# A change to a kernel

A Trainium2 kernel in Tile. Each change is traced through the code before it is run; then its result is given, and at the end why.

## The inputs

From the reference program:

~~~python
kernel_name = 'mk_conv_seq_d4_conv_nchw512_0ebaa5'
~~~

The reference program's inputs, by name, type and shape:

~~~text
x: float32 [8, 512, 32, 32]
L0_conv_gn_scale: float32 [512]
L0_conv_gn_bias: float32 [512]
L0_conv_qkv_w: float32 [1536, 512]
L0_conv_qkv_b: float32 [1536]
L0_conv_proj_w: float32 [512, 512]
L0_conv_proj_b: float32 [512]
L0_conv_inl_w: float32 [512, 512]
L0_conv_inl_b: float32 [512]
L1_conv_Wq: float32 [64, 512]
L1_conv_bq: float32 [64]
L1_conv_Wk: float32 [64, 512]
L1_conv_bk: float32 [64]
L1_conv_Wv: float32 [512, 512]
L1_conv_bv: float32 [512]
L2_conv_bias: float32 [512]
L2_conv_up_filter: float32 [12]
L2_conv_down_filter: float32 [12]
L3_conv_router_w: float32 [8, 512]
L3_conv_router_b: float32 [8]
L3_conv_w1: float32 [8, 128, 512, 1, 1]
L3_conv_w2: float32 [8, 128, 128, 3, 3]
L3_conv_w3: float32 [8, 512, 128, 1, 1]
L3_conv_g1: float32 [128]
L3_conv_b1: float32 [128]
L3_conv_m1: float32 [128]
L3_conv_v1: float32 [128]
L3_conv_g2: float32 [128]
L3_conv_b2: float32 [128]
L3_conv_m2: float32 [128]
L3_conv_v2: float32 [128]
L3_conv_g3: float32 [512]
L3_conv_b3: float32 [512]
L3_conv_m3: float32 [512]
L3_conv_v3: float32 [512]
~~~

## The kernel

This version passes the check below. Parts that the changes do not touch are left out, as marked.

~~~python
from contextlib import ExitStack, nullcontext
import concourse.bass as bass
import concourse.tile as tile
from concourse import mybir
from concourse.bass import ts
from concourse.masks import make_identity
from concourse._compat import with_exitstack
F32 = mybir.dt.float32
BF16 = mybir.dt.bfloat16
AF = mybir.ActivationFunctionType
ALU = mybir.AluOpType
AX = mybir.AxisListType
PSUM = bass.MemoryType.PSUM
DRAM = bass.MemoryType.DRAM
P = 128
B, C, H, W = 8, 512, 32, 32
S = H * W
CC = C // P
SC = S // P
HALF = 512
NH = 8
HD = C // NH
NE = 8
NTAP = 12
SQRT2 = 2.0 ** 0.5
UR, UC = 8, 16
IR, IC = 9, 14
OR, OC = 9, 14
EDGE = 3
NT = 8
QR = C // 2
WX = 2 * C + 9 * P
WU = 2 * C + 12 * P
PARTS = ("A11", "A12", "-A22", "S1", "S2", "S3", "S4")
BOUND = 1e20
def tile_conv_sequence(tc: tile.TileContext, a: dict, out: bass.AP):
    redo = tile_sequence(tc, a, out, False)
    with tc.If(redo > 0):
        tile_sequence(tc, a, out, True)
@with_exitstack
def tile_sequence(ctx: ExitStack, tc: tile.TileContext, a: dict, out: bass.AP, shifted: bool):
    nc = tc.nc
    run = "s" if shifted else "u"
    const = ctx.enter_context(tc.tile_pool(name=f"const_{run}", bufs=1))
    big = ctx.enter_context(tc.tile_pool(name=f"big_{run}", bufs=7))
    work = ctx.enter_context(tc.tile_pool(name=f"work_{run}", bufs=2))
    small = ctx.enter_context(tc.tile_pool(name=f"small_{run}", bufs=4))
    spill = ctx.enter_context(tc.tile_pool(name=f"spill_{run}", bufs=1, space=DRAM))
    ps_sc = ctx.enter_context(tc.tile_pool(name=f"ps_sc_{run}", bufs=2, space=PSUM))
    ps_tp = ctx.enter_context(tc.tile_pool(name=f"ps_tp_{run}", bufs=2, space=PSUM))
    ps_mm = ctx.enter_context(tc.tile_pool(name=f"ps_mm_{run}", bufs=2, space=PSUM))
    def big_tile(name, shape):
        return big.tile(shape, F32, tag="big", name=name)
    def bank(pool=None, name="mm"):
        pool = pool or ps_mm
        return pool.tile([P, HALF], F32, tag="bank", name=name)
    def tmp(name, n=HALF):
        if n == HALF:
            return work.tile([P, n], F32, tag="half", name=name, bufs=2)
        return work.tile([P, n], F32, tag="tmp", name=name, bufs=6)
    def sums(name):
        return work.tile([P, S], F32, tag="sums", name=name, bufs=2)
    def load_x(b):
        t = big_tile(f"x_{b}", [P, CC, S])
        for cc in range(CC):
            nc.sync.dma_start(t[:, cc, :], a["x"][b, ts(cc, P), :])
        return t
    x_next = load_x(0)
    ident = const.tile([P, P], F32, name="ident")
    make_identity(nc, ident)
    group_mean = const.tile([P, P], F32, name="group_mean")
# ... lines 72 to 74 left out
    eps = const.tile([P, 1], F32, name="eps")
    nc.vector.memset(eps, 1e-5)
    def load_const(key, pool=const):
        t = pool.tile(list(a[key].shape), F32, name=key, bufs=1)
        nc.gpsimd.dma_start(t, a[key])
        return t
    gn_scale, gn_bias = load_const("gn_scale"), load_const("gn_bias")
    qkv_b, inl_b, proj_b = load_const("qkv_b"), load_const("inl_b"), load_const("proj_b")
    ones = const.tile([P, P], F32, name="ones")
    nc.vector.memset(ones, 1.0)
    seen = const.tile([P, HALF], F32, name="seen")
    nc.vector.memset(seen, 0.0)
    NG = 2 * CC
    seen_sums = const.tile([P, B, 2 * NG], F32, name="seen_sums")
    nc.vector.memset(seen_sums, 0.0)
    v_row = const.tile([P, C], F32, name="v_row")
    qk1_b = const.tile([P, 1], F32, name="qk1_b")
    nc.gpsimd.dma_start(qk1_b[0:HD, :], a["bq"])
    nc.gpsimd.dma_start(qk1_b[HD:P, :], a["bk"])
    row_bias = const.tile([P, C], F32, name="row_bias")
    bias2 = tmp("bias2")
    up_op = const.tile([P, UR * UC], F32, name="up_op")
    up_left_op = const.tile([P, UR * UC], F32, name="up_left_op")
    dn_op = const.tile([P, OR * OC], F32, name="dn_op")
    up63_op = const.tile([P, P], F32, name="up63_op")
    nc.vector.memset(up63_op, 0.0)
    dn63_op = const.tile([P, 3 * W], F32, name="dn63_op")
    def layer2_constants():
# ... lines 103 to 105 left out
        def scratch(name, n):
            used[0] += n
            assert used[0] <= S, used
            return setup[:, used[0] - n : used[0]]
# ... lines 110 to 117 left out
        }
        for name, (pattern, base, per_partition) in counts.items():
            t = counts[name] = scratch(name, pattern[1])
            nc.gpsimd.iota(
                t, [pattern], base=base, channel_multiplier=per_partition,
                allow_small_or_imprecise_dtypes=True,
            )
        taps_up, taps_dn = scratch("taps_up", NTAP), scratch("taps_dn", NTAP)
        nc.gpsimd.dma_start(taps_up, a["up_filter"].partition_broadcast(P))
        nc.gpsimd.dma_start(taps_dn, a["down_filter"].partition_broadcast(P))
        nc.vector.tensor_scalar_mul(taps_up, taps_up, 2.0)
        def wide(t, n):
            return t.unsqueeze(1).to_broadcast([P, n, NTAP])
        def placed(name, idx, taps):
            n = idx.shape[1]
            t = scratch(f"placed_{name}", n)
            at = apart[:, 0 : n * NTAP].rearrange("p (n k) -> p n k", k=NTAP)
            nc.vector.tensor_tensor(
                at, idx.unsqueeze(2).to_broadcast([P, n, NTAP]), wide(tap, n), ALU.is_equal
            )
            nc.vector.tensor_tensor(at, at, wide(taps, n), ALU.mult)
            nc.vector.tensor_reduce(t, at, AX.X, ALU.add)
            return t
        tap, part = counts["tap"], counts["part"]
        def rows_of(name, width):
            row = scratch(f"row_{name}", 1)
            first = counts[f"first_{name}"]
            nc.vector.tensor_scalar(first, first, part, None, ALU.is_le)
            nc.vector.tensor_reduce(row, first, AX.X, ALU.add)
            col = scratch(f"col_{name}", 1)
            nc.vector.scalar_tensor_tensor(col, row, float(-width), part, ALU.mult, ALU.add)
            return row, col
        def tap_index(name, mul, by):
            t = counts[name]
            add = scratch(f"add_{name}", 1)
            nc.vector.tensor_scalar_mul(add, by, float(mul))
            nc.vector.tensor_scalar_add(t, t, add)
            return t
        def outer(op, rows, cols):
            nr, ncol = rows.shape[1], cols.shape[1]
            nc.vector.tensor_tensor(
                op.rearrange("p (r c) -> p r c", c=ncol),
                rows.unsqueeze(2).to_broadcast([P, nr, ncol]),
                cols.unsqueeze(1).to_broadcast([P, nr, ncol]),
                ALU.mult,
            )
        yield
        in_c, in_r = rows_of("in", IR)
        indices = {name: tap_index(name, -2, in_r) for name in ("ur",)}
        indices |= {name: tap_index(name, -2, in_c) for name in ("uc", "ucl")}
        yield
        up_rr, up_cc = rows_of("up", UC)
        indices |= {"dr": tap_index("dr", 1, up_rr), "dc": tap_index("dc", -1, up_cc)}
        yield
        in_c, in_r = rows_of("in63", 3)
        indices |= {
            "ur63": tap_index("ur63", -2, in_r), "uc63": tap_index("uc63", -2, in_c),
            "dr63": counts["dr63"], "dc63": tap_index("dc63", -1, part),
        }
        yield
        rows = {}
        for op, row, col, taps in (
            (up_op, "ur", "uc", taps_up), (up_left_op, "ur", "ucl", taps_up),
            (dn_op, "dr", "dc", taps_dn), (up63_op[:, 0 : 2 * W], "ur63", "uc63", taps_up),
            (dn63_op, "dr63", "dc63", taps_dn),
        ):
            if row not in rows:
                rows[row] = placed(row, indices[row], taps)
                yield
            cols = placed(col, indices[col], taps)
            outer(op, rows[row], cols)
            yield
    ypad = [
        spill.tile([(H + 5) * W, C], F32, name=f"ypad_{run}_{i}", tag=f"ypad_{i}") for i in range(2)
    ]
    rim0 = tmp("rim0")
    nc.gpsimd.memset(rim0, 0.0)
    def late_loads():
        nc.sync.dma_start(v_row, a["v_b"].partition_broadcast(P))
        nc.sync.dma_start(row_bias, a["bv"].partition_broadcast(P))
        nc.sync.dma_start(bias2, a["bias"].partition_broadcast(P))
        for t in ypad:
            nc.sync.dma_start(t[0 : 3 * W], rim0[0 : 3 * W])
            nc.sync.dma_start(t[(H + 3) * W :], rim0[0 : 2 * W])
    pooled = const.tile([P, CC, B], F32, name="pooled")
    router_w = const.tile([P, CC, NE], F32, name="router_w")
    router_b = const.tile([P, NE], F32, name="router_b")
    rw = const.tile([P, B, NE], F32, name="rw")
    mixed = [spill.tile([P, WX], F32, name=f"mixed_{run}_{b}", tag=f"mixed_{b}") for b in range(B)]
    def route(b):
        mean = small.tile([P, CC], F32, tag="mean", bufs=1, name=f"mean_{b}")
        nc.vector.tensor_scalar_mul(mean, pooled[:, :, b], 1.0 / S)
        ps = bank(ps_tp, f"router_{b}")
        for cc in range(CC):
            nc.tensor.matmul(
                ps[:, 0:NE], mean[:, cc : cc + 1].to_broadcast([P, P]), router_w[:, cc, :],
                start=(cc == 0), stop=(cc == CC - 1),
            )
        nc.vector.tensor_add(rw[:, b, :], ps[:, 0:NE], router_b)
        nc.scalar.activation(rw[:, b, :], rw[:, b, :], AF.Sigmoid)
    def premix(b):
        half = NE // 2
        read = big_tile(f"experts_{b}", [P, 2, NE, QR])
        pieces = [(at, min(QR, WX - at)) for at in range(0, WX, QR)]
        views, made = {}, {}
        def load(i):
            at, n = pieces[i]
            if i % 3 < 2:
                views[i] = [read[:, i % 3, ts(h, half), 0:n] for h in range(2)]
                nc.sync.dma_start(read[:, i % 3, :, 0:n], a["experts"][:, :, at : at + n])
                return
            views[i] = [
                sums(f"experts_{b}_{i}_{h}").rearrange("p (e n) -> p e n", e=half)[:, :, 0:n]
                for h in range(2)
            ]
            for h in range(2):
                nc.sync.dma_start(views[i][h], a["experts"][:, ts(h, half), at : at + n])
        for i in range(3):
            load(i)
        yield
        for i, (at, n) in enumerate(pieces):
            lo, hi = views.pop(i)
            def scaled(e):
                for h, t in enumerate((lo, hi)):
                    which = e + half * h
                    nc.scalar.activation(
                        t[:, e, :], t[:, e, :], AF.Copy, scale=rw[:, b, which : which + 1]
                    )
            def added(dst, x, y):
                nc.gpsimd.tensor_add(dst, x, y)
            if i % 2 == 0:
                acc = tmp(f"mix_{b}_{i}")
            dst = acc[:, (i % 2) * QR : (i % 2) * QR + n]
            scaled(0)
            scaled(1)
            added(lo[:, 0:2, :], lo[:, 0:2, :], hi[:, 0:2, :])
            scaled(2)
            added(lo[:, 2, :], lo[:, 2, :], hi[:, 2, :])
            added(lo[:, 0, :], lo[:, 0, :], lo[:, 2, :])
            scaled(3)
            added(lo[:, 3, :], lo[:, 3, :], hi[:, 3, :])
            added(lo[:, 1, :], lo[:, 1, :], lo[:, 3, :])
            added(dst, lo[:, 0, :], lo[:, 1, :])
            if i % 2 == 1 or i == len(pieces) - 1:
                first = at + n - (i % 2 * QR + n)
                nc.gpsimd.dma_start(mixed[b][:, first : at + n], acc[:, 0 : at + n - first])
            if i + 3 < len(pieces):
                load(i + 3)
            yield
    spilled = [spill.tile([C, S], F32, name=f"spill_{run}_{b}", tag=f"spill_{b}") for b in range(B)]
    def row_shifts(name, q, k, dst):
        neg_max = small.tile([P, SC], F32, tag="neg_max", name=f"neg_max_{name}")
        for ic in range(SC):
            ps = ps_sc.tile([P, S], F32, tag="scores", name=f"rows_{name}_{ic}")
            for h in range(2):
                nc.tensor.matmul(
                    ps[:, ts(h, HALF)], q[h][:, ts(ic, P)], k[h], start=True, stop=True
                )
            nc.vector.tensor_reduce(neg_max[:, ic : ic + 1], ps, AX.X, ALU.max, negate=True)
        ps = ps_sc.tile([P, S], F32, tag="scores", name=f"shift_{name}")
        for ic in range(SC):
            nc.tensor.transpose(ps[0:1, ts(ic, P)], neg_max[:, ic : ic + 1], ident)
        for d in dst:
            nc.vector.tensor_copy(d, ps[0:1, :])
    def scores_T(ps, k, q, shift):
        for r in range(2):
            nc.tensor.matmul(ps[r], k[r], q[r], start=True, stop=(shift is None))
        if shift is not None:
            for r in range(2):
                nc.tensor.matmul(
                    ps[r], ones[HD * r : HD * r + 1, :], shift[r], start=False, stop=True
                )
    def channel_stats(b, x):
        stats = sums(f"stats_{b}")[:, 0 : CC * 2 * 6].rearrange(
            "p (c h s) -> p c h s", c=CC, h=2
        )
        mv = small.tile([P, CC, 2], F32, tag="mv", bufs=2, name=f"mv_{b}")
        for cc in range(CC):
            for h in range(2):
                nc.vector.bn_stats(stats[:, cc, h, :], x[:, cc, ts(h, HALF)])
            nc.vector.bn_aggr(mv[:, cc, :], stats[:, cc, :, :].rearrange("p h s -> p (h s)"))
        return mv
    def norm_factors(b, mv):
        mean_c, var_c = mv[:, :, 0], mv[:, :, 1]
        ps = bank(ps_tp, f"gn_mean_{b}")
        nc.tensor.matmul(ps[:, 0:CC], group_mean, mean_c, start=True, stop=True)
        mean = small.tile([P, CC], F32, tag="gmean", bufs=2, name=f"gmean_{b}")
        nc.vector.tensor_copy(mean, ps[:, 0:CC])
        dev = small.tile([P, CC], F32, tag="gdev", bufs=2, name=f"gdev_{b}")
        nc.vector.tensor_sub(dev, mean_c, mean)
        nc.vector.tensor_mul(dev, dev, dev)
        nc.vector.tensor_add(dev, dev, var_c)
        ps = bank(ps_tp, f"gn_var_{b}")
        nc.tensor.matmul(ps[:, 0:CC], group_mean, dev, start=True, stop=True)
        mul = small.tile([P, CC], F32, tag="gmul", bufs=2, name=f"gmul_{b}")
        nc.scalar.activation(mul, ps[:, 0:CC], AF.Sqrt, bias=eps)
        nc.vector.reciprocal(mul, mul)
        nc.vector.tensor_mul(mul, mul, gn_scale)
        add = small.tile([P, CC], F32, tag="gadd", bufs=2, name=f"gadd_{b}")
        nc.vector.tensor_mul(add, mean, mul)
        nc.vector.tensor_sub(add, gn_bias, add)
        return mul, add
    def group_norm(b, x, mul, add):
        h = big_tile(f"h_{b}", [P, CC, S])
        for cc in range(CC):
            nc.vector.tensor_scalar(
                h[:, cc, :], x[:, cc, :], mul[:, cc : cc + 1], add[:, cc : cc + 1],
                ALU.mult, ALU.add,
            )
        return h
    def project(ps, w, col, src, sh):
        for cc in range(CC):
            nc.tensor.matmul(
                ps, w[:, cc, col : col + P], src[:, cc, ts(sh, HALF)],
                start=(cc == 0), stop=(cc == CC - 1),
            )
    stored = {
        key: spill.tile([P, len(PARTS), 2, QR], F32, name=f"stored_{run}_{key}", tag=f"w_{key}")
        for key in ("q", "k", "v", "inl", "proj", "v1")
    }
    def weight(key, b):
        if not b:
            return weight_sums(key, *weight_quarters(key, tmp(f"raw_{key}", S)))
        t = wpool.tile([P, len(PARTS), 2, QR], F32, tag="w", name=f"w_{key}_{b}", bufs=3)
        nc.sync.dma_start(t, stored[key])
        return t
    def weight_quarters(key, raw):
        t = wpool.tile([P, len(PARTS), 2, QR], F32, tag="w", name=f"w_{key}_0", bufs=3)
        src = a["qkv_wT"][:, "qkv".index(key) * C :] if key in "qkv" else a[key + "_wT"]
        raw = raw.rearrange("p (a cc o) -> p a cc o", a=2, o=QR)
        a21, a22 = raw[:, 0], raw[:, 1]
        for dst, i, j in ((t[:, 0], 0, 0), (t[:, 1], 0, 1), (a21, 1, 0), (a22, 1, 1)):
            nc.sync.dma_start(
                dst, src[j * QR : j * QR + QR, i * QR : i * QR + QR].rearrange(
                    "(cc p) o -> p cc o", p=P
                )
            )
        return t, a21, a22
    def weight_sums(key, t, a21, a22, held=None):
        if held is not None:
            for i in (3, 5, 2):
                nc.gpsimd.tensor_copy(t[:, i, 0, 0:1], held)
        nc.gpsimd.tensor_add(t[:, 3], a21, a22)
        nc.gpsimd.tensor_sub(t[:, 4], t[:, 3], t[:, 0])
        nc.gpsimd.tensor_sub(t[:, 5], t[:, 0], a21)
        nc.gpsimd.tensor_sub(t[:, 6], t[:, 1], t[:, 4])
        nc.gpsimd.tensor_scalar(t[:, 2], a22, -1.0, None, ALU.mult)
        nc.gpsimd.dma_start(stored[key], t)
        return t
    def first_sums(t, a21, a22, held):
        nc.vector.tensor_copy(t[:, 3, 0, 0:1], held)
        nc.vector.tensor_add(t[:, 3], a21, a22)
        nc.vector.tensor_sub(t[:, 4], t[:, 3], t[:, 0])
    def first_rest(t, a21, a22):
        nc.vector.tensor_copy(t[:, 5, 0, 0:1], t[:, 4, 0, 0:1])
        nc.vector.tensor_sub(t[:, 5], t[:, 0], a21)
        nc.scalar.mul(t[:, 2], a22, -1.0)
        nc.vector.tensor_sub(t[:, 6], t[:, 1], t[:, 4])
        nc.gpsimd.dma_start(stored["q"], t)
        return t
    def sum_tiles(name):
        made = big_tile(f"T_{name}", [P, 8, HALF])
        at = ((0, 1), (7, 2), (6, 3), (5, 4))
        return [[made[:, i, :] for i in pair] for pair in at]
    def quarter_sum(t, src, cc, which):
        b11, b12 = src[:, cc, 0:HALF], src[:, cc, HALF:S]
        b21, b22 = src[:, cc + 2, 0:HALF], src[:, cc + 2, HALF:S]
        operands = ((b12, b11), (b22, t[0][cc]), (b22, b12), (t[1][cc], b21))
        for i in which:
            nc.vector.tensor_sub(t[i][cc], *operands[i])
    def quarter_sums(name, src):
        t = sum_tiles(name)
        for cc in range(2):
            quarter_sum(t, src, cc, range(4))
        return t
    def product(name, wt, src, sums_of, made, rows=False, within=None):
        banks = {"A": [bank(name=f"{name}_A{u}") for u in range(2)]}
        for key in "XY":
            two = ps_sc.tile([P, S], F32, tag="scores", name=f"{name}_{key}")
# ... lines 397 to 403 left out
        for what, key, part, data in order:
            part = wt[:, PARTS.index(part)]
            if isinstance(data, int):
                data = sums_of[data]
            else:
                data = [data[:, cc] for cc in range(2)]
            opens = what in ("P1", "U2", "C22")
            steps = [(u, s, cc) for u in range(2) for s in range(2 if rows else 1) for cc in range(2)]
            if within is not None and what == "U2":
                steps.sort(key=lambda step: step[2])
            for u, s, cc in steps:
                ps = banks[key][u]
                if rows:
                    at = (2 * u + s) * P
                    dst, lhs, rhs = ps[:, ts(s, QR)], data[cc][:, at : at + P], part[:, cc]
                else:
                    dst, lhs, rhs = ps, part[:, cc, ts(u, P)], data[cc]
                nc.tensor.matmul(
                    dst, lhs, rhs, start=(opens and s == 0 and cc == 0),
                    stop=(cc == 1 and s == rows), skip_group_check=True,
                )
                if within is not None and what == "P1" and (u, cc) == (0, 1):
                    within()
            for u in range(2):
                made(what, u, banks[key][u])
            yield
    def all_of(gen):
        for _ in gen:
            pass
    def pair_tmp(name):
        t = tmp(name, S)
        return [t[:, ts(u, HALF)] for u in range(2)]
    def channels(name, dst, bias):
        keep = {}
        def made(what, u, ps):
# ... lines 439 to 446 left out
            elif what in ("U2", "U3"):
                nc.vector.tensor_add(keep[what][u], ps, keep["P1"][u])
            else:
                at, add, term = {
                    "C22": (dst[:, u + 2, second], hi, "U3"),
# ... lines 452 to 456 left out
    def positions(name, dst, row=None):
        keep = {}
        def made(what, u, ps):
            def at(half, cols):
                return dst[:, 4 * half + 2 * u : 4 * half + 2 * u + 2, ts(cols, QR)]
            def two(t):
                return t.rearrange("p (s o) -> p s o", o=QR)
            def wide(cols):
                return row[:, ts(cols, QR)].unsqueeze(1).to_broadcast([P, 2, QR])
# ... lines 466 to 470 left out
            first = two(keep["P1"][u])
            second = first if row is None else two(keep["P1+"][u])
            if what == "P1":
                if row is None:
                    nc.scalar.copy(first, ps)
                else:
                    nc.vector.tensor_add(first, ps, wide(0))
                    nc.vector.tensor_add(second, ps, wide(1))
            elif what == "C11":
                if row is None:
                    nc.scalar.copy(at(0, 0), ps)
                else:
                    nc.vector.tensor_add(at(0, 0), ps, wide(0))
            elif what in ("U2", "U3"):
                nc.vector.tensor_add(two(keep[what][u]), ps, first if what == "U2" else second)
            else:
                to, term = {
                    "C22": (at(1, 1), two(keep["U3"][u])),
# ... lines 489 to 493 left out
    def inner_step(name, hf):
        keep = {}
        def step(t, c, half):
            dst = hf[:, c, ts(half, HALF)]
            nc.vector.scalar_tensor_tensor(dst, t, 0.1, dst, ALU.mult, ALU.add)
        def tanh(t, ps, c):
            nc.scalar.activation(t, ps, AF.Tanh, bias=inl_b[:, c : c + 1])
        def made(what, u, ps):
# ... lines 502 to 508 left out
            elif what in ("U2", "U3"):
                nc.vector.tensor_add(keep[what][u], ps, keep["P1"][u])
            else:
                term, c = {"C22": ("U3", u + 2), "C21": ("P1", u + 2), "C12": ("U2", u)}[what]
                t = keep[term][u]
# ... lines 514 to 521 left out
    def residual(name, x):
        keep = {}
        def made(what, u, ps):
# ... lines 525 to 536 left out
            if add is None:
                nc.vector.tensor_add(dst, ps, dst)
            else:
                nc.vector.scalar_tensor_tensor(dst, ps, add, dst, ALU.add, ALU.add)
            t = keep["P1"][u]
# ... lines 542 to 549 left out
    def layer0(b, x, norm, w):
# ... lines 551 to 554 left out
        if b == 0:
            w["q"] = first_rest(*held["q"])
            for key in "kv":
                w[key] = weight_sums(key, *held[key], t[3][1][:, 0:1])
        fixed = tc.manual_schedule(engines={mybir.EngineType.Activation, mybir.EngineType.SP}) if b else nullcontext()
        with fixed:
            q = big_tile(f"q_{b}", [P, CC, S])
            parts = product(f"q_{b}", w["q"], h, t, channels(f"q_{b}", q, qkv_b[:, 0:CC]))
            for _ in range(2):
                next(parts)
            mixing = iter(())
            if b:
                mixing = premix(b - 1)
                next(mixing)
                route(b - 1)
            for _ in range(2):
                next(mixing, None)
            all_of(parts)
            if b == 0:
# ... lines 574 to 579 left out
            for _ in range(2):
                next(parts)
            early = small.tile([P, 1], F32, tag="early", bufs=1, name=f"early_{b}")
            tc.keep_in_program_order(nc.scalar.activation(early, eps, AF.Exp))
            for _ in range(3):
                next(mixing, None)
            all_of(parts)
            w["proj"] = weight("proj", b)
            for _ in range(2):
                next(mixing, None)
            v = big_tile(f"v_{b}", [P, SC, C])
            parts = product(f"v_{b}", w["v"], h, t, positions(f"v_{b}", v, v_row), rows=True)
            next(parts)
            all_of(mixing)
            all_of(parts)
            w["v1"] = weight("v1", b)
# ... lines 596 to 609 left out
        def scores(t):
# ... lines 611 to 615 left out
            else:
                pair = ps_sc.tile([P, S], F32, tag="scores", name=f"scores_{b}_{t}")
                ps = [pair[:, ts(r, HALF)] for r in range(2)]
            for r in range(2):
                for c in range(2):
                    nc.tensor.matmul(
                        ps[r][rows[c]],
                        k[rows[r], oc, jc * P + c * HD : jc * P + c * HD + HD],
                        q[rows[r], oc, ts(sh, HALF)],
                        start=True, stop=(shifts is None),
                    )
            if shifts is not None:
                for r in range(2):
                    for c in range(2):
                        nc.tensor.matmul(
                            ps[r][rows[c]], ones[HD * r : HD * r + 1, 0:HD],
                            shifts[HD * r : HD * r + 1, oc, ts(sh, HALF)],
                            start=False, stop=True,
                        )
            e = tmp(f"e_{b}_{t}", S)
            if apart:
                for r in range(2):
                    nc.scalar.activation(e[:, ts(r, HALF)], ps[r], AF.Exp, scale=HD ** -0.5)
            else:
                nc.scalar.activation(e, pair, AF.Exp, scale=HD ** -0.5)
            exps[t] = e
# ... lines 642 to 651 left out
        def weighted(t):
# ... lines 653 to 665 left out
            if jc == SC - 1:
                part = tmp(f"part_{b}_{g}", HALF)
                nc.scalar.copy(part, avs[g][0])
                nc.vector.tensor_add(hf[:, oc, ts(sh, HALF)], avs[g][1], part)
        def totalled(g):
            acc, ps = accs.pop(g), avs.pop(g)[0]
            for r in range(2):
                nc.tensor.matmul(
                    ps[rows[r]], ones[:, 0:HD], acc[:, ts(r, HALF)], start=True, stop=True
                )
            totals[g] = ps
            copies[g] = tmp(f"inv_{b}_{g}", HALF)
        def inverse(g, part):
            at = ts(part, QR)
            nc.vector.reciprocal(copies[g][:, at], totals[g][:, at])
        def scaled(g):
            oc, sh = groups[g]
            dst = hf[:, oc, ts(sh, HALF)]
            nc.vector.tensor_mul(dst, dst, copies[g])
        def copied(g):
            inv = copies.pop(g)
            nc.scalar.activation(
                inv, inv, AF.Copy, accum_out=seen_sums[:, b, NG + g : NG + g + 1]
            )
        def closing(g, at):
            if at == 0:
                totalled(g)
                inverse(g, 0)
            elif at == 1:
                inverse(g, 1)
            elif at == 2:
                scaled(g)
            elif at == 5:
                copied(g)
        lag, steps, last_g = 2, len(groups) * SC, len(groups) - 1
        totals = {}
        engines = mybir.EngineType
        with tc.manual_schedule(engines={engines.PE, engines.DVE, engines.Activation}):
            for i in range(steps + lag):
                if i < steps:
# ... lines 706 to 713 left out
            def last_total():
                quarter_sum(t_hf, hf, 0, (0, 1))
                for at in range(3):
                    closing(last_g, at)
                quarter_sum(t_hf, hf, 1, (0, 1))
                quarter_sum(t_hf, hf, 0, (2, 3))
                quarter_sum(t_hf, hf, 1, (2, 3))
# ... lines 721 to 723 left out
            for _ in range(2):
                next(inner)
            copied(last_g)
        operators = layer2_constants() if b == 0 else iter(())
        next(operators, None)
        all_of(inner)
        for it in (1, 2):
# ... lines 731 to 733 left out
            for i, _ in enumerate(parts):
                for _ in range(2 if i < 4 else 0):
                    next(operators, None)
        all_of(operators)
        if b + 1 < B:
# ... lines 739 to 743 left out
    def layer1(b, x, w, midway):
# ... lines 745 to 748 left out
        v = big_tile(f"v1_{b}", [P, SC, C])
        values = product(f"v1_{b}", w["v1"], x, t_x, positions(f"v1_{b}", v), rows=True)
        next(values)
        for sh in range(2):
            ps = bank(ps_tp, name=f"qk1_{b}_{sh}")
            project(ps, w["qk1"], 0, x, sh)
            keys = ps[HD:P, :].rearrange("d (p r j) -> d p r j", r=2, j=P)
            for r in range(2):
                dst = k[rows[r], 2 * sh : 2 * sh + 2, :]
                if r == 0:
                    nc.vector.tensor_scalar_add(q[rows[r], ts(sh, HALF)], ps[0:HD, :], qk1_b[0:HD, :])
                    nc.vector.tensor_scalar_add(dst, keys[:, :, r, :], qk1_b[HD:P, :])
                else:
                    nc.scalar.activation(
                        q[rows[r], ts(sh, HALF)], ps[0:HD, :], AF.Identity, bias=qk1_b[0:HD, :]
# ... lines 764 to 776 left out
        inv = small.tile([P, SC], F32, tag="inv1", bufs=2, name=f"inv1_{b}")
# ... lines 778 to 796 left out
        def totals(sh):
            acc = accs.pop(sh)
            both = acc[:, 0:HALF]
            nc.vector.tensor_add(both, both, acc[:, HALF:S])
            ps = bank(ps_tp, f"total1_{b}_{sh}")
            for u in range(4):
                nc.tensor.matmul(
                    ps[:, u : u + 1], both[:, ts(u, P)], ones[:, 0:1], start=True, stop=True
                )
            at = slice(4 * sh, 4 * sh + 4)
# ... lines 807 to 809 left out
        for _ in range(2):
            next(values)
        for first in range(0, SC, 2):
            for t in (first, first + 1):
                scores(t)
            next(values)
        all_of(values)
        if b + 1 < B:
# ... lines 818 to 827 left out
        def write(eng, ic, cols):
            eng.dma_start(ypad[b % 2][3 * W + P * ic : 3 * W + P * ic + P, cols], y[:, ic, cols])
# ... lines 830 to 849 left out
    def weighted_rows(b, eT, v, inv, y, written):
# ... lines 851 to 858 left out
        def by_two(op, dst, one, two):
            for h in range(2):
                j = slice(2 * h, 2 * h + 2)
                op(dst[:, j], one[:, j], two[:, j])
        add, sub = nc.vector.tensor_add, nc.vector.tensor_sub
        banks = {"A": [bank(name=f"av1_{b}_A{u}") for u in range(2)]}
        for key in "XY":
            two = ps_sc.tile([P, S], F32, tag="scores", name=f"av1_{b}_{key}")
            banks[key] = [two[:, ts(u, HALF)] for u in range(2)]
        keep = {what: pair_tmp(f"av1_{b}_{what}") for what in ("P1", "U2", "W")}
        def scaled(src, ic, col):
            for i in range(2):
                dst = y[:, ic + i, ts(col, QR)]
                nc.vector.scalar_tensor_tensor(
                    dst, src[:, ts(i, QR)], inv[:, ic + i : ic + i + 1], dst, ALU.mult, ALU.add
                )
        def made(what, u, ps):
# ... lines 876 to 882 left out
            elif what == "W":
                add(w, ps, p1)
            else:
                t, half, col = {"C12": (u2, 0, 1), "C22": (w, 1, 1), "C21": (p1, 1, 0)}[what]
                add(t, ps, t)
# ... lines 888 to 898 left out
        ):
            for u in range(2):
                ps = banks[key][u]
                for s in range(2):
                    for j in range(4):
                        at = (2 * u + s) * P
                        nc.tensor.matmul(
                            ps[:, ts(s, QR)], left[:, j, at : at + P], right[:, j, :],
                            start=(what in ("P1", "U2", "W") and s == 0 and j == 0),
                            stop=(s == 1 and j == 3), skip_group_check=True,
                        )
                made(what, u, ps)
# ... lines 911 to 914 left out
    class Halo:
        def __init__(self, b):
            self.b, self.src, self.pairs = b, ypad[b % 2], {}
            self.last = work.tile([3 * W, C], F32, tag="halo63", name=f"halo63_{b}", bufs=1)
        def tile(self, t):
            if t // 2 not in self.pairs:
                self.pairs[t // 2] = big_tile(f"halo_{self.b}_{t // 2}", [P, 8, C])
            return self.pairs[t // 2][:, 4 * (t % 2) : 4 * (t % 2) + 4, :]
        def read(self, dst, row, col, nr, ncol):
            at = self.src[row * W + col]
            pixels = bass.AP(at.tensor, at.offset, [[C, ncol], [W * C, nr], [1, C]])
            nc.sync.dma_start(dst[0 : ncol * nr], pixels)
        def columns(self, c):
            if c == 0:
                return 0, IC - EDGE, up_left_op
            return 8 * c - 3, IC - EDGE * (c == 3), up_op
        def load(self, t):
            for c in range(4):
                at, n, _ = self.columns(c)
                self.read(self.tile(t)[:, c, :], 4 * t, at, IR, n)
        def load_last(self):
            self.read(self.last, H, 0, 3, W)
    def layer2(b, halo, freed=lambda t: None):
        up = []
        def leak(dst, ps, name):
            t = tmp(f"leak_{name}")[0 : dst.shape[0], :]
            nc.scalar.mul(t, ps, 0.2 * SQRT2)
            nc.vector.scalar_tensor_tensor(dst, ps, SQRT2, t, ALU.mult, ALU.max)
        def upsample(t):
# ... lines 944 to 946 left out
            for c in (0, 2):
# ... lines 948 to 950 left out
                else:
                    pair = ps_sc.tile([P, S], F32, tag="scores", name=f"up_{b}_{t}_{c}")
                    ps = [pair[:, ts(i, HALF)] for i in range(2)]
                for i in range(2):
                    _, n, op = halo.columns(c + i)
                    nc.tensor.matmul(
                        ps[i], op[0 : IR * n, :], halo.tile(t)[0 : IR * n, c + i, :],
                        start=True, stop=True,
                    )
                for i in range(2):
                    leak(up[t][:, c + i, :], ps[i], f"{b}_{t}_{c + i}")
        halves = [slice(0, HD), slice(HD, P)]
        def down_block(rows, cc, first, last, t, c, opens, closes):
            r0, r1 = max(4 * t - 3, 0), min(4 * t + 5, H - 1)
            c0, c1 = max(8 * c - 3, 0), min(8 * c + 10, W - 1)
            k = P - UC if t == 0 else P
            op = dn_op[0:k].rearrange("p (r c) -> p r c", c=OC)
            for s, part in enumerate(halves):
                nc.tensor.matmul(
                    rows[part, r0 - first : r1 + 1 - first, c0 : c1 + 1],
                    up[t][0:k, c, ts(2 * cc + s, HD)],
                    op[:, r0 - 4 * t + 3 : r1 + 4 - 4 * t, c0 - 8 * c + 3 : c1 + 4 - 8 * c],
                    start=opens, stop=closes, skip_group_check=True,
                )
        def downsample(first, last, ts_):
            ends = last == H - 1
            banks = [bank((ps_mm, ps_tp)[cc // 2], f"dn_{b}_{cc}_{first}") for cc in range(CC)]
            for late in range(2):
                for cc in range(CC):
                    rows = banks[cc].rearrange("p (h w) -> p h w", w=W)
                    for t in ts_[-1:] if late else ts_[:-1]:
                        for c in range(4):
                            down_block(
# ... lines 984 to 989 left out
        def evicted(cc, ps, rows, first, ends):
            zr = z[:, cc, :].rearrange("p (h w) -> p h w", w=W)
            for s, part in enumerate(halves if ends else ()):
                nc.tensor.matmul(
                    ps[part, (29 - first) * W : (32 - first) * W],
                    up63[:, ts(2 * cc + s, HD)], dn63_op,
                    start=False, stop=True, skip_group_check=True,
                )
            if first == 0:
                nc.scalar.copy(zr[:, 0:14, :], rows[:, 0:14, :])
            elif first == 9:
                nc.vector.tensor_add(zr[:, 9:14, :], rows[:, 0:5, :], zr[:, 9:14, :])
                nc.vector.tensor_copy(zr[:, 14:22, :], rows[:, 5:13, :])
            else:
                nc.vector.tensor_add(zr[:, 17:22, :], rows[:, 0:5, :], zr[:, 17:22, :])
                nc.scalar.copy(zr[:, 22:32, :], rows[:, 5:15, :])
                nc.vector.tensor_reduce(pooled[:, cc, b : b + 1], z[:, cc, :], AX.X, ALU.add)
                if b + 1 < B:
                    nc.sync.dma_start(spilled[b][ts(cc, P), :], z[:, cc, :])
        with tc.manual_schedule(engines={mybir.EngineType.PE}):
            for t in range(3):
                upsample(t)
# ... lines 1012 to 1018 left out
            ps = bank(ps_tp, name=f"up_{b}_63")
            nc.tensor.matmul(ps, up63_op[0 : 3 * W, :], halo.last, start=True, stop=True)
            up63 = tmp(f"up63_{b}")
            leak(up63, ps, f"{b}_63")
            freed(6)
            downsample(17, 31, (5, 6, 7))
        return z
    with tc.tile_pool(name=f"weights_{run}", bufs=1) as wpool:
        w = {}
        held = {"q": weight_quarters("q", tmp("raw_q", S))}
        raw = big_tile("raw_kv", [P, 2, S])
        for i, key in enumerate("kv"):
            held[key] = weight_quarters(key, raw[:, i, :])
        w["qk1"] = wpool.tile([P, CC, P], F32, name="w_qk1")
# ... lines 1033 to 1046 left out
            def midway():
                if not last:
                    stats.append(channel_stats(b + 1, x_next))
# ... lines 1050 to 1053 left out
    pool3 = ctx.enter_context(tc.tile_pool(name=f"layer3_{run}", bufs=2))
    def load_z(b):
        t = big_tile(f"z3_{b}", [P, CC, S])
        for cc in range(CC):
            nc.sync.dma_start(t[:, cc, :], spilled[b][ts(cc, P), :])
        return t
    bn = []
    for i in (1, 2, 3):
        g, be, m, v = (load_const(f"{c}{i}", pool3) for c in "gbmv")
# ... lines 1063 to 1068 left out
    rim = pool3.tile([P, H + 2, W + 2], F32, bufs=1, name="rim")
    nc.gpsimd.memset(rim, 0.0)
    def load_weights(b):
        wt = pool3.tile([P, WU], F32, tag="weights", name=f"weights_{b}")
        u = wt[:, C : C + 12 * P].rearrange("p (y s o) -> p y s o", y=3, s=4)
        for dst, first, last in (
            (wt[:, 0:C], 0, C),
            (u[:, :, 0:3, :], C, C + 9 * P),
            (wt[:, C + 12 * P :], C + 9 * P, WX),
        ):
            src = mixed[b][:, first:last]
            if first == C:
                src = src.rearrange("p (y s o) -> p y s o", y=3, s=3)
            nc.sync.dma_start(dst, src)
        return wt
    def transform_weights(b):
        u = wts[b][:, C : C + 12 * P].rearrange("p (y s o) -> p y s o", y=3, s=4)
        g0, g1, g2, even = (u[:, :, i, :] for i in range(4))
        nc.scalar.mul(g1, g1, 0.5)
        nc.vector.tensor_add(even, g0, g2)
        nc.vector.scalar_tensor_tensor(even, even, 0.5, g1, ALU.mult, ALU.subtract)
        nc.vector.scalar_tensor_tensor(g1, g1, 2.0, even, ALU.mult, ALU.add)
    def out_of_bounds():
        within = tmp("within")
        nc.vector.tensor_scalar(within, seen, BOUND, None, ALU.is_le)
        count = small.tile([P, 1], F32, tag="count", name="count")
        nc.vector.tensor_reduce(count, within, AX.X, ALU.add)
        columns = seen_sums.rearrange("p b g -> p (b g)")
        nc.vector.tensor_scalar(columns, columns, BOUND, None, ALU.is_le)
        count0 = small.tile([P, 1], F32, tag="count0", name="count0")
        nc.vector.tensor_reduce(count0, columns, AX.X, ALU.add)
        nc.vector.tensor_add(count, count, count0)
        return count
    def counted(count):
        ps = bank(ps_tp, "within")
        nc.tensor.matmul(ps[0:1, 0:1], count, ones[:, 0:1], start=True, stop=True)
        redo = small.tile([P, 1], mybir.dt.int32, tag="redo", name="redo")
        nc.vector.tensor_scalar(redo[0:1, :], ps[0:1, 0:1], P * (HALF + B * 2 * NG) - 0.5, None, ALU.is_lt)
        return nc.values_load(redo[0:1, 0:1], min_val=0, max_val=1)
    def c1(b, g):
        ps = bank(ps_tp, name=f"c1_{b}_{g}")
        project(ps, wts[b][:, 0:C].rearrange("p (cc o) -> p cc o", o=P), 0, zs[b], g)
        nc.scalar.activation(
            rim[:, 1 + 16 * g : 17 + 16 * g, 1 : W + 1],
            ps.rearrange("p (h w) -> p h w", w=W),
            AF.Relu, bias=bn[0][1], scale=bn[0][0],
        )
    def spread(b):
        d = [rim[:, :, k : k + W - 1 : 2] for k in range(4)]
        t = pool3.tile([P, 4, (H + 2) * W // 2], F32, tag="spread", bufs=1, name=f"spread_{b}")
        to = [t[:, i, :].rearrange("p (h w) -> p h w", w=W // 2) for i in range(4)]
        nc.vector.tensor_add(to[1], d[1], d[2])
        nc.vector.tensor_sub(to[3], d[3], d[1])
        nc.vector.tensor_sub(to[2], d[2], d[1])
        nc.vector.tensor_sub(to[0], d[0], d[2])
        return t
    def c2(b, ps, i, start, stop):
        slot = (0, 1, 3, 2)[i]
        for ky in range(3):
            at = C + (4 * ky + slot) * P
            nc.tensor.matmul(
                ps, wts[b][:, at : at + P], spreads[b][:, i, 16 * ky : 16 * ky + HALF],
                start=(start and ky == 0), stop=(stop and ky == 2), skip_group_check=True,
            )
    def c3(b, h2):
        z = zs[b]
        banks = []
        for oc in range(CC):
            if oc == 2:
                banks.append([bank(ps_tp, f"c3_{b}_{oc}_{i}") for i in range(2)])
            else:
                pair = ps_sc.tile([P, S], F32, tag="scores", name=f"c3_{b}_{oc}")
                banks.append([pair[:, ts(i, HALF)] for i in range(2)])
                banks[oc].append(pair)
        def multiply(oc, i):
            at = C + 12 * P + oc * P
            nc.tensor.matmul(
                banks[oc][i], wts[b][:, at : at + P], h2[:, ts(i, HALF)], start=True, stop=True
            )
        def finish(oc):
            scale, bias = bn[2][0][:, oc : oc + 1], bn[2][1][:, oc : oc + 1]
            parts = 2 if b + 1 == B and oc == CC - 1 else 1
            n = S // parts
            for part in range(parts):
                dst = z[:, oc, ts(part, n)]
                apart = dst.rearrange("p (n i) -> p i n", i=2)
                if oc == 2:
                    for i in (1, 0):
                        nc.vector.scalar_tensor_tensor(
                            apart[:, i], banks[oc][i], scale, apart[:, i], ALU.mult, ALU.add
                        )
                else:
                    pair = banks[oc][2].rearrange("p (i n) -> p i n", i=2)
                    nc.vector.scalar_tensor_tensor(
                        apart, pair[:, :, ts(part, n // 2)], scale, apart, ALU.mult, ALU.add
                    )
                nc.scalar.activation(dst, dst, AF.Relu, bias=bias)
                nc.sync.dma_start(out[b, ts(oc, P), ts(part, n)], dst)
        for i in (1, 0):
            for oc in range(2):
                multiply(oc, i)
                if i == 0:
                    finish(oc)
        for oc in (2, 3):
            for i in (1, 0):
                multiply(oc, i)
            finish(oc)
    wts, zs, spreads = {}, {}, {}
    def freed(t):
        if t == 4:
            zs[0] = load_z(0)
            wts[0] = load_weights(0)
    zs[B - 1] = layer2(B - 1, halo, freed)
    redo = count = None
    with tc.manual_schedule(engines={mybir.EngineType.PE}):
        transform_weights(0)
        for g in range(2):
            c1(0, g)
        spreads[0] = spread(0)
        mixing = premix(B - 1)
        route(B - 1)
        for b in range(B):
            more = b + 1 < B
            if more:
                if b + 2 < B:
                    zs[b + 1] = load_z(b + 1)
                wts[b + 1] = load_weights(b + 1)
            main, odd = (bank(name=f"c2_{b}_{i}") for i in range(2))
            one, two = tmp(f"one_{b}"), tmp(f"two_{b}")
            h2 = tmp(f"h2_{b}", S)
            c2(b, main, 1, True, False)
            nc.scalar.copy(one, main)
            c2(b, odd, 3, True, True)
            if more:
                c1(b + 1, 0)
            c2(b, main, 2, False, False)
            nc.scalar.copy(two, main)
            nc.vector.scalar_tensor_tensor(one, one, 2.0, two, ALU.mult, ALU.subtract)
            nc.vector.tensor_add(one, odd, one)
            nc.scalar.activation(
                h2[:, ts(1, HALF)], one, AF.Relu, bias=bn[1][1], scale=bn[1][0]
            )
            if more:
                c1(b + 1, 1)
                transform_weights(b + 1)
            c2(b, main, 0, False, True)
            nc.scalar.activation(
                h2[:, ts(0, HALF)], main, AF.Relu, bias=bn[1][1], scale=bn[1][0]
            )
            if more:
                spreads[b + 1] = spread(b + 1)
            c3(b, h2)
            for _ in range(2 if b < 5 else 0):
                next(mixing, None)
            if shifted:
                continue
            if b == 5:
                count = out_of_bounds()
            elif b == 6:
                redo = counted(count)
    return redo
def _layout(inp):
    import numpy as np
    def chunks(v):
        return v.reshape(-1, P).T
    def row(v):
        return v.reshape(-1)
    got = {
        "x": inp["x"].reshape(B, C, S),
        "gn_scale": chunks(inp["L0_conv_gn_scale"]),
        "gn_bias": chunks(inp["L0_conv_gn_bias"]),
        "qkv_wT": inp["L0_conv_qkv_w"].T,
        "qkv_b": chunks(inp["L0_conv_qkv_b"]),
        "v_b": row(inp["L0_conv_qkv_b"][2 * C :]),
        "proj_wT": inp["L0_conv_proj_w"].T,
        "proj_b": chunks(inp["L0_conv_proj_b"]),
        "inl_wT": inp["L0_conv_inl_w"].T,
        "inl_b": chunks(inp["L0_conv_inl_b"]),
        "q1_wT": inp["L1_conv_Wq"].T,
        "k1_wT": inp["L1_conv_Wk"].T,
        "v1_wT": inp["L1_conv_Wv"].T,
        "bq": inp["L1_conv_bq"].reshape(HD, 1),
        "bk": inp["L1_conv_bk"].reshape(HD, 1),
        "bv": row(inp["L1_conv_bv"]),
        "bias": row(inp["L2_conv_bias"]),
        "up_filter": row(inp["L2_conv_up_filter"]),
        "down_filter": row(inp["L2_conv_down_filter"]),
        "router_wT": inp["L3_conv_router_w"].T,
        "router_b": row(inp["L3_conv_router_b"]),
    }
    w1 = inp["L3_conv_w1"].reshape(NE, P, CC, P).transpose(3, 0, 2, 1).reshape(P, NE, C)
    w2 = inp["L3_conv_w2"].transpose(2, 0, 3, 4, 1).reshape(P, NE, 9 * P)
    w3 = inp["L3_conv_w3"].reshape(NE, C, P).transpose(2, 0, 1)
    got["experts"] = np.concatenate([w1, w2, w3], axis=2)
    for i in (1, 2, 3):
        for c in "gbmv":
            got[f"{c}{i}"] = chunks(inp[f"L3_conv_{c}{i}"])
    return {k: np.ascontiguousarray(v) for k, v in got.items()}
def kernel(**inputs):
    import numpy as _np
    import concourse.bacc as _bacc
    import concourse.tile as _tile
    from concourse import mybir as _mybir
    from concourse.bass_utils import run_bass_kernel_spmd as _run
    nc = _bacc.Bacc("TRN2", target_bir_lowering=False, num_devices=1)
    arrays, args = {}, {}
    for name, v in _layout({k: _np.asarray(v) for k, v in inputs.items()}).items():
        arrays[f"in_{name}_dram"] = v
        args[name] = nc.dram_tensor(
            f"in_{name}_dram", v.shape, _mybir.dt.from_np(v.dtype), kind="ExternalInput"
        ).ap()
    out = nc.dram_tensor("out_0_dram", (B, C, S), F32, kind="ExternalOutput").ap()
    with _tile.TileContext(nc) as tc:
        tile_conv_sequence(tc, args, out)
    r = _run(nc, [arrays], core_ids=[0])
    return r.results[0]["out_0_dram"].reshape(B, C, H, W)
~~~

## The check

Each version is built for the chip and then run in the instruction-level simulator with its race detector on. The run must end, and the outputs must be finite and agree with the reference within bounds. A version can fail by a data race, a semaphore race, a deadlock, NaN or inf, wrong values, a read of memory that it has not written, or a refusal by the build. The simulator fills memory that was never written with NaN and refuses most reads of bytes that still belong to an earlier tile. Tile gives a tile its slot at its first write; tiles of one tag take their slots in the order in which the code first writes them, while other ready work may be reordered; a deadlock over slots is found when the kernel is built.

## Change 1, to the kernel above

~~~diff
--- before.py
+++ after.py
@@ -215,7 +215,7 @@
             )
         nc.vector.tensor_add(rw[:, b, :], ps[:, 0:NE], router_b)
         nc.scalar.activation(rw[:, b, :], rw[:, b, :], AF.Sigmoid)
-    def premix(b):
+    def premix(b, halves=False):
         half = NE // 2
         read = big_tile(f"experts_{b}", [P, 2, NE, QR])
         pieces = [(at, min(QR, WX - at)) for at in range(0, WX, QR)]
@@ -250,6 +250,8 @@
             dst = acc[:, (i % 2) * QR : (i % 2) * QR + n]
             scaled(0)
             scaled(1)
+            if halves:
+                yield
             added(lo[:, 0:2, :], lo[:, 0:2, :], hi[:, 0:2, :])
             scaled(2)
             added(lo[:, 2, :], lo[:, 2, :], hi[:, 2, :])
@@ -1180,13 +1182,15 @@
             wts[0] = load_weights(0)
     zs[B - 1] = layer2(B - 1, halo, freed)
     redo = count = None
-    with tc.manual_schedule(engines={mybir.EngineType.PE}):
+    engines = mybir.EngineType
+    with tc.manual_schedule(engines={engines.PE, engines.DVE, engines.Activation}):
         transform_weights(0)
         for g in range(2):
             c1(0, g)
+        mixing = premix(B - 1, halves=True)
+        next(mixing)
+        route(B - 1)
         spreads[0] = spread(0)
-        mixing = premix(B - 1)
-        route(B - 1)
         for b in range(B):
             more = b + 1 < B
             if more:
@@ -1198,6 +1202,8 @@
             h2 = tmp(f"h2_{b}", S)
             c2(b, main, 1, True, False)
             nc.scalar.copy(one, main)
+            for _ in range(2):
+                next(mixing, None)
             c2(b, odd, 3, True, True)
             if more:
                 c1(b + 1, 0)
@@ -1217,9 +1223,8 @@
             )
             if more:
                 spreads[b + 1] = spread(b + 1)
+            next(mixing, None)
             c3(b, h2)
-            for _ in range(2 if b < 5 else 0):
-                next(mixing, None)
             if shifted:
                 continue
             if b == 5:
~~~

### Trace

1. The diff, hunk by hunk.
 - `premix(b, halves=False)` gains a parameter; no buffer changes.
 - `if halves: yield` splits each piece after `scaled(0)`, `scaled(1)` and before the first `added`. It touches `lo`/`hi` (in `read`, tag "big", or `sums`, tag "sums") and `acc` (tag "half").
 - The layer-3 block goes from manual scheduling of PE only to PE, DVE and Activation.
 - `premix(B - 1, halves=True)`, one `next`, and `route(B - 1)` move before `spread(0)`. This touches the tag "big" slot for `experts_7`, two "sums" slots, a `ps_tp` bank and `rw[:, 7, :]`.
 - Two `next(mixing, None)` calls enter between `nc.scalar.copy(one, main)` and `c2(b, odd, ...)`.
 - One `next` goes before `c3`; the old two after `c3` are removed.

2. Generator count. `WX` = 2*512 + 9*128 = 2176 and `QR` = 256, so the pieces start at 0, 256, ..., 2048: nine pieces, the last with n = 128. Before, there was one opening yield plus nine, met by 2 calls in trips 0 to 4. Now there is one opening yield plus 18, and 3 calls per trip after the opening one. Piece i uses calls 2i+1 and 2i+2.
 - Trip 0: calls 1, 2, 3, that is both halves of piece 0 and the first half of piece 1.
 - Trip 1: calls 4, 5, 6, that is the second half of piece 1 and all of piece 2.
 - Trip 5: calls 16, 17, 18, that is the second half of piece 7 and all of piece 8.

 Is `mixed[7]` complete before it is loaded? `load_weights(7)` is traced in trip 6, and the last store of piece 8 in trip 5. The write precedes the read in the code, so the dependency is recorded. The count closes.

3. Does `route(B - 1)` come before the first use of `rw[:, 7, :]`? The opening `next` only runs `load(0..2)`; the first `scaled(0)` is call 1 in trip 0, after `route`. `pooled[:, :, 7]` is written in `evicted` during `layer2(B - 1, ...)`, which returned earlier. This closes.

4. Legality of the moved instructions: `scaled` is an ACTIVATE with a `[P, 1]` SBUF scale and `added` is GpSimd on SBUF only. Neither puts a PSUM operand on GpSimd. No instruction form is new.

5. PSUM: `main` and `odd` come from `ps_mm` with 2 bufs. The inserted calls use no bank. `route` uses one `ps_tp` bank, read by `nc.vector.tensor_add`, after which it is released. In `c2(b, main, 1, True, False)` the group is opened, and `copy(one, main)` reads a partial sum; the Trainium skill's PSUM page allows a synchronised read of one. That part is unchanged.

6. Slots of tag "half". `tmp(name)` with n = HALF gives `tag="half", ... bufs=2`, so there are two slots. In layer 3 the users are `one`, `two` and the `mix_7_i` accumulators: `acc = tmp(f"mix_{b}_{i}")` takes the default n = HALF. `h2` has n = S and uses "tmp" with 6 bufs, so it does not take part.

 First writes in trip 0, in code order:
 - `one_0`: `nc.scalar.copy(one, main)`.
 - `mix_7_0`: `added(dst, lo[:, 0, :], lo[:, 1, :])` at the end of piece 0, run by call 2.
 - `two_0`: `nc.scalar.copy(two, main)`, after `c2(b, main, 2, ...)`.

 Three tiles are claimed from two slots, so `two_0` needs `one_0` or `mix_7_0` to be released first.

7. When is `one_0` released? It is read by `scalar_tensor_tensor(one, one, 2.0, two, ...)`, then by `tensor_add(one, odd, one)` and by the Relu activation into `h2`. All of these come after `two_0` has been written, since the first one reads `two`. It cannot free the slot for `two_0`.

8. When is `mix_7_0` released? The store condition is `i % 2 == 1 or i == len(pieces) - 1`, so i = 0 issues no store. The tile is written again at columns 256 to 511 by piece 1 and stored there: `nc.gpsimd.dma_start(mixed[b][:, first : at + n], acc[...])`. That line is reached in call 4, in trip 1. It depends on piece 1's `added` chain, which reads the results of `scaled(0)` to `scaled(3)`. `scaled(0)` and `scaled(1)` of piece 1 are traced in call 3, just before `c3(0, h2)`, and `scaled(2)` and `scaled(3)` in call 4. All are `nc.scalar.activation`, and all stand after `nc.scalar.copy(two, main)` on the same engine.

9. Can the scheduler bring those activations forward? With Activation outside the manual set it could: the Act work of piece 1 has no data dependency on `two_0`. The old code also had an open accumulator: `mix_7_0` was written at the end of trip 0, and `one_1`, `two_1` followed in trip 1. With two slots, `two_1` had to wait for piece 1, and piece 1's `scaled` calls could pass the waiting copy because only PE was fixed. This accounts for the earlier version building. The changed line `engines={engines.PE, engines.DVE, engines.Activation}` now fixes Activation to the written order, as the name and its use around the attention loop indicate. The copy to `two_0` then stands ahead of piece 1's activations.

10. The cycle: `copy(two_0)` waits for a "half" slot. The slot of `mix_7_0` waits for piece 1's store, the store for the `added` chain, and that chain for `scaled` on Activation. `scaled` waits behind `copy(two_0)` in fixed order. The other slot, `one_0`, waits on `two_0` itself. Could `two_0` be placed before `mix_7_0`? Tiles of one tag are first written in code order, and call 2 precedes the copy, so no. Could leftovers of layer 2 (`leak` temporaries, `up63`) matter? They only take further slots and cannot add one.

11. Remaining places, briefly. `experts_7` now claims its "big" slot before `z3_1`; part of the other "big" users lies in left-out lines, so that total is not formed. The "sums" pair is replaced for pieces 5 and 8, each after its earlier `added` reads, so it closes. `spread` on DVE stays after `c1(0, g)` and has its data.

12. Weighing: counts, data and banks hold. The slot cycle of step 10 arises in the first trip of the layer-3 loop, for both values of `shifted`, and does not depend on timing. It rests only on manual scheduling keeping Activation in written order. The forecast is a deadlock over the two "half" slots, found while the kernel is built.

Verdict before the run: it deadlocks (chance of passing: 5 in 100).

### Result

The version deadlocked.

~~~text
DeadlockException: Deadlock detected!
Tile weights_2_20171 (needed by I-20172, InstDMACopy from kernel.py::1084) is waiting for a slot of tag 'weights' of pool 'layer3_u' (bufs=2); all of that tag's slots are held by weights_0_19840, weights_1_20072.
Tile experts_7_5_0_20246 (needed by I-20248, InstDMACopy from kernel.py::234) is waiting for a slot of tag 'sums' of pool 'work_u' (bufs=2); all of that tag's slots are held by experts_7_2_0_20049, experts_7_2_1_20050.
Tile z3_5_20485 (needed by I-20486, InstDMACopy from kernel.py::1060) is waiting for a slot of tag 'big' of pool 'big_u' (bufs=7); all of that tag's slots are held by experts_7_20046, z3_0_19835, z3_1_20067, z3_2_20166, z3_3_20276, z3_4_20376, z_7_19616.
Tile two_0_20079 (needed by I-20113, InstTensorCopy from kernel.py::1211) is waiting for a slot of tag 'half' of pool 'work_u' (bufs=2); all of that tag's slots are held by mix_7_0_20085, one_0_20078.
If the tiles on a line above must be live at the same time, raise bufs= for their tag or give some of them another tag.
  line 1286, in kernel: with _tile.TileContext(nc) as tc:
~~~

## Trying a fix

Step 10 found this cycle. The message's last tile line matches it: `two_0_20079` waits for tag 'half' (bufs=2), held by `mix_7_0_20085` and `one_0_20078`. A repair must take `one` and `two` off that tag; `pair_tmp` places both in one 'tmp' slot, without new space.

~~~diff
--- before.py
+++ after.py
@@ -1199,5 +1199,5 @@
                 wts[b + 1] = load_weights(b + 1)
             main, odd = (bank(name=f"c2_{b}_{i}") for i in range(2))
-            one, two = tmp(f"one_{b}"), tmp(f"two_{b}")
+            one, two = pair_tmp(f"one_{b}")
             h2 = tmp(f"h2_{b}", S)
             c2(b, main, 1, True, False)
~~~

In this loop, tag 'half' then serves only the accumulators and `within`: two slots suffice, since each accumulator is stored before the third claim. Tag 'tmp' has six slots for `h2` and the pair, both freed each trip, and no pool grows. The 'weights', 'sums' and 'big' waits in the message look downstream of the stalled Activation order. The remaining risk is a second cycle among the three fixed engines, likely through left-out lines; it seems small. Chance of passing: 88 in 100.

The patched version passed the check.

The run confirms that freeing "half" of `one` and `two` ends the deadlock and that no second cycle stands behind it; the patched version was not run on a chip. The patch cures the fault and keeps every hunk of the change. It gives up one of six "tmp" slots per pair, and `one` and `two` are released together. "A repair must take `one` and `two` off that tag" is too strong: moving the accumulator, `acc = tmp(f"mix_{b}_{i}")`, would also open the cycle.

## Why change 1 failed

The deciding rule is that, with an engine held in written order, a write that waits for a slot must not stand ahead, on that engine, of work which the release of each of the holders needs. The slot count comes from the code and the message. That manual scheduling holds Activation in written order is read from its use. Before the change Activation was outside the set, so the `scaled` calls could likely pass the waiting copy.

On a chip. The build stops while the instructions are being ordered, so no program exists and nothing reaches a chip.

The trace in hindsight. Steps 6 to 8 and 10 decided it, and the message shows the waiting tile and both holders. One statement is false: step 6 names only `one`, `two` and the `mix_7_i` accumulators as users of "half" in layer 3, but `within = tmp("within")` in `out_of_bounds` takes that tag too, in trip 5 of the unshifted run. The stall in trip 0 comes before it, so the verdict is not affected. The recounts hold: nine pieces, 18 calls after the opening one, three in each of trips 0 to 5, the store of piece 1 in call 4.

Step 9 rested on an inference about manual scheduling, and its account of why the earlier kernel built is likely, not shown by the message. Step 11 left the "big" total unformed; the message shows all seven of its slots held while `z3_5` waits behind the stall, and the patched version leaves that tag alone and passes.

To carry over. When an engine is put under manual scheduling, or a generator's steps are moved between two first writes of one tag, list the tag's live tiles at each first write. Where they fill its slots, check that some holder's last access, and all the work which that access depends on, can run without anything that stands behind the waiting write on an engine whose order is fixed. Here the last access of `mix_7_0` is a DMA issued from GpSimd, which is not in the set, but the data it stores needs `scaled` on Activation.
